# A change to a kernel

A Trainium2 kernel in raw Bass. Each change is traced through the code before it is run; then its result is given, and at the end why.

## The inputs

The reference program's inputs, by name, type and shape:

~~~text
x: float32 [12500, 96]
src: int32 [400000]
dst: int32 [400000]
edge_attr_16: float32 [400000, 16]
L0_gnn_W1: float32 [96, 96]
L0_gnn_att_src1: float32 [96]
L0_gnn_att_dst1: float32 [96]
L0_gnn_b1: float32 [96]
L0_gnn_W2: float32 [96, 96]
L0_gnn_att_src2: float32 [96]
L0_gnn_att_dst2: float32 [96]
L0_gnn_b2: float32 [96]
L0_gnn_gn_weight: float32 [96]
L0_gnn_gn_bias: float32 [96]
L0_gnn_gn_mean_scale: float32 [96]
~~~

## The kernel

This version passes the check below. Parts that the changes do not touch are left out, as marked.

~~~python
from contextlib import ExitStack
import concourse.bass as bass
from concourse import mybir
P = 128
C = 96
BLOCK = 125
BPW = 4
WIN = BLOCK * BPW
ROW = C + 3
SUMS = C + 2
STATE = C + 3
SLOPE_ATT = 0.2
# ... lines 13 to 17 left out
CT = 25
# ... lines 19 to 21 left out
W = 64
CE = CT * P
# ... lines 24 to 36 left out
HI = 50
KN = 2 * HI
CODE = JW * HI
SW = 32
# ... lines 41 to 44 left out
DW = 256
DB = 5
DCAP = DW * DB
DLOW = DCAP - 128
DMAX = DCAP + 64
# ... lines 50 to 54 left out
PAIRS = KN // 2
# ... lines 56 to 60 left out
I32 = mybir.dt.int32
BF16 = mybir.dt.bfloat16
U8 = mybir.dt.uint8
AX = mybir.AxisListType.X
# ... lines 65 to 67 left out
    def start(self, ins):
        ins.then_inc(self.sem, 1)
        self.n += 1
    def settle(self):
        self.eng.wait_ge(self.sem, self.turn + self.n)
    def link(self, ins):
        self.start(ins)
        self.settle()
# ... lines 76 to 82 left out
def gat_kernel(nc, x, src, dst, W1, as1, ad1, b1, W2, as2, ad2, b2, gn_w, gn_b, gn_ms, out):
    N = x.shape[0]
    E = src.shape[0]
    NW = N // WIN
    TILES = E // P
    NCH = TILES // CT
    NG = NCH * GROUPS
    assert N % WIN == 0 and E % P == 0 and x.shape[1] == C
    assert TILES % CT == 0 and NCH <= P
    FIRST_TAIL = HEAD_CHUNKS - 1
    TAIL_CHUNKS = NCH - FIRST_TAIL
# ... lines 94 to 96 left out
    assert NT <= COL_TILES and COL_TILES == COL_GROUPS * BLOCK and NB < NCH
    assert N == BLOCK * KN and BUILT >= HEAD_CHUNKS * CE and TAIL_CHUNKS >= RING + DB * BLOCK_TURNS
    def chunks_of(l):
        return NCH if l == 0 else TAIL_CHUNKS
    def first_of(l):
        return 0 if l == 0 else FIRST_TAIL
    with ExitStack() as ctx:
# ... lines 104 to 112 left out
        dst_pad = dram("dst_pad", [E + 2], I32)
        counts_d = dram("counts_d", [BLOCK, (DMAX + SW) * KN // 4])
        BXW = BPW * C
        acc = sb("acc", [P, N + W])
# ... lines 117 to 126 left out
        minus = sb("minus", [P, 2], I32)
# ... lines 128 to 137 left out
        first_i = sb("first_i", [P, NG], I32)
        first_f = sb("first_f", [P, NG])
        first_all = sb("first_all", [P, NG])
        viol = sb("viol", [P, 4])
        flag = sb("flag", [P, 1], I32)
        head_big = sb("head_big", [P, 1])
        flag_two = sb("flag_two", [P, 1], I32)
        head_viol = sb("head_viol", [1, 8])
        node_a = sb("node_a", [P, 2, KN])
# ... lines 147 to 149 left out
        offs = sb("offs", [1, RING, 16], I32)
        masked = sb("masked", [P, 3])
        t_int = sb("t_int", [P, RING, 4, P], I32)
# ... lines 153 to 159 left out
        arena = sb("arena", [P, 2 * CE])
        row_v, row_next = arena[:, 0:CE], arena[:, CE:2 * CE]
        fr = sb("fr", [P, 4])
        c_idx = sb("c_idx", [P, RING, CT], I32)
# ... lines 164 to 172 left out
        g_src = sb("g_src", [P, 1], I32)
        g_dst = sb("g_dst", [P, 1], I32)
        g_dstrow = sb("g_dstrow", [P, P], I32)
        g_sidx = sb("g_sidx", [P, 1], I32)
# ... lines 177 to 203 left out
        last_i = last_i.bitcast(I32)
        bins, oh_lo, oh_code, junk_b = parts(arena, 2 * SW * KN // 4, 2 * HALF * CODE // 2, 2 * HALF * CODE // 2, SW * KN // 4)
        bulk = parts(arena[:, 2 * SW * KN // 4:], *([COL_GROUPS * P] * 4))
        bulk_i = [bulk[k].bitcast(I32) for k in range(2)]
# ... lines 208 to 212 left out
        iota_wide_i = arena[:, 0:CODE].bitcast(I32)
        t_first, t_last, iota_wide, bases, carries = parts(spare, COL_TILES, COL_TILES, CODE, NB + 1, NB + 1)
        t_first, t_last, bases, carries = t_first.bitcast(I32), t_last.bitcast(I32), bases.bitcast(I32), carries.bitcast(I32)
# ... lines 216 to 223 left out
        counts = arena.bitcast(U8).rearrange("p (d k) -> p k d", k=KN)
# ... lines 225 to 247 left out
        pad_written firsts_in first_row first_spread check_in check_done centred square_used edges_done flag_psum flag_ready
        wt_psum wt_copied square_made var_ready std_ready acc_clear
# ... lines 250 to 252 left out
        prep_in prep_made turned idx_ready dl_ready expanded onehot_turned onehot_copied awin_split own_psum own_ready
        v_col v_turned local_ready ends_turned chains_ready chains_turned m_ready m_turned
        scored factor_ready scaled summed added
        tiles_in zero_filled flag_two_ready
# ... lines 257 to 268 left out
        either = [[sem(f"layer_{l}_{k}") for k in range(21)] for l in range(2)]
# ... lines 270 to 273 left out
        def since(eng, sem_, value):
            if not isinstance(value, int) or value > 0:
                eng.wait_ge(s[sem_] if isinstance(sem_, str) else sem_, value)
# ... lines 277 to 297 left out
        def over_first(eng, turn, chain=None, per_round=0):
# ... lines 299 to 308 left out
            for c in range(rounds * RING, NCH):
# ... lines 310 to 339 left out
                general(l)
        def window_starts(engine, c):
            _, starts = nc.values_load_multi_w_load_instructions(
                first_i[0:1, bass.ds(c * GROUPS, GROUPS)], engines=(engine,), min_val=0, max_val=N - 1,
                skip_runtime_bounds_check_because="the flag sends targets outside of the nodes and wider spans to the general path")
            return starts
        def of_window(ap, w):
            return ap[bass.ds(w * WIN, WIN), :].rearrange("(p b) c -> p b c", b=BPW)
        def cols(w):
            return bass.ds(w * WIN, WIN)
        x_loads = [(w, min(X_LOAD, NW - w)) for w in range(0, NW, X_LOAD)]
        block = ctx.enter_context(nc.Block())
        @block.sync
        def _(sp):
            def passed():
                sp.sem_inc(s["sp_passed"], 1)
            for k, (w, n) in enumerate(x_loads):
                sp.dma_start(big[0:BLOCK, w * BXW:(w + n) * BXW].rearrange("p (w c) -> p w c", c=BXW),
                             x[w * WIN:(w + n) * WIN, :].rearrange("(w p b) c -> p w (b c)", p=BLOCK, b=BPW)).then_inc(x_loaded[k], 16)
            def column(ap):
                return ap.rearrange("(c a) -> c a", a=1)
            for to, of in ((wraw[0:C, 0, :], W1), (wraw[0:C, 1, :], W2),
                           (avec[0:C, 0:1], column(as1)), (avec[0:C, 1:2], column(ad1)),
                           (avec[0:C, 2:3], column(as2)), (avec[0:C, 3:4], column(ad2)),
                           (gn[0:C, 0:1], column(b1)), (gn[0:C, 1:2], column(b2)),
                           (gn[0:C, 2:3], column(gn_w)), (gn[0:C, 3:4], column(gn_b)), (gn[0:C, 4:5], column(gn_ms))):
                sp.dma_start(to, of).then_inc(s["weights_in"], 16)
            by_tile = dst[0:BUILT].rearrange("(t a) -> a t", a=P)
            sp.dma_start(t_first[0:1, 0:NT], by_tile[0:1, :], allow_slow_non_contiguous=True).then_inc(s["tiles_in"], 16)
            sp.dma_start(t_last[0:1, 0:NT], by_tile[P - 1:P, :], allow_slow_non_contiguous=True).then_inc(s["tiles_in"], 16)
            by_group = dst.rearrange("(g a) -> a g", a=GT * P)
# ... lines 371 to 383 stand in the diff
                    sp.wait_ge(s["y_ready"], l * NW + w + 1)
                    passed()
                    sp.dma_start(y_d[l][:, cols(w)], Y[0:C, r, :]).then_inc(ring["y_written"][r], 16)
                    sp.wait_ge(s["tab_copied"], l * NW + w + 1)
                    passed()
                    sp.dma_start(of_window(table, w), tabs[0:BLOCK, r, :, :]).then_inc(ring["table_written"][r], 16)
                over(sp, NW, turn)
            def fast(l):
                count, base = chunks_of(l), first_of(l)
                def load_indices(i, r):
                    if not exists(count, i, r):
                        return
                    c = base + i * RING + r
                    q = l * NCH + i * RING + r
                    since(sp, "prep_made", q)
                    passed()
                    for k, (ap, shift) in enumerate(((src, 0), (dst_pad, 1), (dst_pad, 2), (dst_pad, 0))):
                        sp.dma_start(t_int[0:CT, r, k, :], ap[bass.ds(c * CE + shift, CE)].rearrange("(t p) -> t p", p=P)).then_inc(s["prep_in"], 16)
                def load_windows(i, r):
                    if not exists(count, i, r):
                        return
                    starts = window_starts(mybir.EngineType.SP, base + i * RING + r)
                    since(sp, "awin_split", l * NCH + i * RING + r + 1 - RING)
                    passed()
                    for k, first in enumerate(starts):
                        sp.dma_start(a_win[0:W, r, k, :], table[bass.ds(first, W), C + 1:ROW]).then_inc(ring["awin_in"][r], 16)
                def load_columns():
                    for k, ap in enumerate((src, dst)):
                        sp.dma_start(bulk_i[k][0:BLOCK, :].rearrange("p (g e) -> p g e", g=COL_GROUPS),
                                     ap[0:COL_TILES * P].rearrange("(g p e) -> p g e", p=BLOCK, e=P)).then_inc(s["cols_in"], 16)
                def flush(i, r):
                    if not exists(NB, i, r):
                        return
                    c = i * RING + r
                    sp.wait_ge(s["binned"], BT * (c + 1))
                    passed()
                    since(sp, "flushed", 16 * c)
                    passed()
                    _, (at,) = nc.values_load_multi_w_load_instructions(bases[0:1, bass.ds(c, 1)], engines=(mybir.EngineType.SP,), min_val=0, max_val=DMAX,
                        skip_runtime_bounds_check_because="the flag sends targets outside of the nodes and wider spans to the general path")
                    sp.dma_start(counts_d[:, bass.ds(at * (KN // 4), SW * KN // 4)], bins_w[0:BLOCK, r % 2, :]).then_inc(s["flushed"], 16)
                def load_head(b, u):
                    if u == 0:
                        sp.wait_ge(s["head_free"], b + 1)
                        passed()
                        sp.dma_start(arena[0:BLOCK, :], counts_d[:, bass.ds(b * (DW * KN // 4), DW * KN // 4)]).then_inc(s["counts_in"], 16)
                    first = H_PER_TURN * (u - HEAD_FIRST + 1)
                    for j in range(first, first + H_PER_TURN) if u > HEAD_FIRST - 2 else ():
                        if not 0 <= j < NW:
                            continue
                        if j >= HP:
                            sp.wait_ge(s["applied"], b * PAIRS + BPW // 2 * (j - HP + 1))
                        passed()
                        sp.dma_start(head_h[0:BLOCK, j % HP, :, :],
                                     table[0:N, :].rearrange("(p k) c -> p k c", k=KN)[:, j * BPW:(j + 1) * BPW, :]).then_inc(head_in[j % HP], 16)
                def turn(i, r, head=None):
                    load_indices(*step(i, r, 3))
                    load_windows(*step(i, r, 2))
                    if l == 0:
# ... lines 443 to 455 stand in the diff
                else:
                    sp.dma_start(node_a[0:BLOCK, 0, :], table[0:N, C + 1:C + 2].rearrange("(p k) c -> p (k c)", k=KN),
                                 allow_slow_non_contiguous=True).then_inc(s["node_in"], 16)
                    sp.dma_start(head_a[:, :, :], table[0:DCAP, C + 1:ROW].rearrange("(b p) c -> p b c", p=P),
                                 allow_slow_non_contiguous=True).then_inc(s["node_in"], 16)
                    over_tail(sp, turn)
            def general(l):
                all_landed(sp, "table_written", NW, l + 1)
                def make_state(w):
                    since(sp, g[l]["gi_written"], 16 * w)
                    passed()
                    sp.dma_start(g_init[0:BLOCK, :, :], of_window(table, w)).then_inc(g[l]["gi_in"], 16)
                    sp.wait_ge(g[l]["gi_ready"], w + 1)
                    passed()
                    sp.dma_start(of_window(state, w), g_init[0:BLOCK, :, :]).then_inc(g[l]["gi_written"], 16)
                make_state(0)
                with sp.Fori(1, NW) as w:
                    make_state(w)
                def tile(t):
                    since(sp, g[l]["e_scattered"], 16 * t)
                    passed()
                    sp.dma_start(g_src[:, :], src[bass.ds(t * P, P)].rearrange("(p a) -> p a", a=1)).then_inc(g[l]["e_src"], 16)
                    sp.dma_start(g_dst[:, :], dst[bass.ds(t * P, P)].rearrange("(p a) -> p a", a=1)).then_inc(g[l]["e_dst"], 16)
                    sp.dma_start(g_dstrow[:, :], dst[bass.ds(t * P, P)].rearrange("(a p) -> a p", a=1).to_broadcast([P, P])).then_inc(g[l]["e_dstrow"], 16)
                tile(0)
                with sp.Fori(1, TILES) as t:
                    tile(t)
                sp.wait_ge(g[l]["e_scattered"], 16 * TILES)
                def read_state(w):
                    since(sp, g[l]["gb_turned"], w)
                    passed()
                    sp.dma_start(g_init[0:BLOCK, :, :], of_window(state, w)).then_inc(g[l]["gb_in"], 16)
                read_state(0)
                with sp.Fori(1, NW) as w:
                    read_state(w)
                sp.wait_ge(g[l]["gb_copied"], NW)
            def load_inputs(l):
                all_landed(sp, "y_written", NW, l + 1)
                sp.wait_ge(s["edges_done"], l + 1)
                for row in range(2):
                    sp.dma_start(z_col[0:BLOCK, row, :], acc[C + row:C + row + 1, 0:N]).then_inc(s["z_moved"], 16)
                def load(i, r):
                    if not exists(NW, i, r):
                        return
                    w = i * RING + r
                    since(sp, "h_spread", l * NW + w + 1 - RING)
                    passed()
                    sp.dma_start(Y[0:C, r, :], y_d[l][:, cols(w)]).then_inc(ring["y_in"][r], 16)
                for r in range(RING):
                    load(0, r)
                sp.wait_ge(s["z_split"], l + 1)
                for k in range(PARTS):
# ... lines 508 to 517 stand in the diff
            load_inputs(0)
            store_windows(1)
            sp.wait_ge(s["flag_two_ready"], 1)
            unordered = sp.value_load(flag_two[0:1, 0:1], min_val=0, max_val=1)
            edges(sp, unordered, fast, general, 1)
            load_inputs(1)
            sp.wait_ge(s["gn_ready"], 2)
            def load_last(i, r):
                w = i * RING + r
                since(sp, "v_ready", w + 1 - RING)
                passed()
                sp.dma_start(res[0:C, r, :], y_d[0][:, cols(w)]).then_inc(ring["y_in"][r], 16)
                pi, pr = step(i, r, -RING)
                if exists(NW, pi, pr):
                    sp.wait_ge(ring["table_written"][pr], 16 * rounds_of(NW, 2, pi, pr))
                    passed()
                sp.dma_start(xout[0:BLOCK, r, :, :], of_window(x, w)).then_inc(ring["x_in"][r], 16)
            over(sp, NW, load_last)
        @block.gpsimd
        def _(pool):
            made = Chain(pool, s["own_pool"])
            made.link(pool.memset(ident[:, :], 0.0))
            made.link(pool.memset(ones[:, :], 1.0))
            made.link(pool.memset(zeros[:, :], 0.0))
            made.link(pool.memset(ones_b[:, :], 1.0))
            made.link(pool.affine_select(out=ident[:, :], in_=ident[:, :], compare_op=ALU.not_equal, fill=1.0, base=0,
                                         pattern=[[-1, P]], channel_multiplier=1))
            made.link(pool.affine_select(out=lower[:, :], in_=ones[:, :], compare_op=ALU.is_gt, fill=0.0, base=0,
                                         pattern=[[-1, P]], channel_multiplier=1))
            made.link(pool.memset(wext[:, :, :], 0.0))
            made.link(pool.memset(wext[C:C + 1, :, C:C + 1], 1.0))
            made.link(pool.memset(minus[:, :], -1))
# ... lines 550 to 555 left out
            pool.memset(acc[:, :], 0.0).then_inc(s["acc_clear"], 1)
            last_node = pool.to_reg(N - 1)
            def fast(l):
                def turn(i, r):
                    q = l * NCH + i * RING + r
# ... lines 561 to 595 left out
        def _(act):
            own = Chain(act, s["own_scalar"])
# ... lines 598 to 609 left out
            def fast(l):
                own = Chain(act, own_sems["scalar", "fast", l])
                count = chunks_of(l)
                def indices(i, r):
                    if not exists(count, i, r):
                        return
                    q = l * NCH + i * RING + r
                    act.wait_ge(s["turned"], q + 1)
                    own.link(act.activation(c_dl[:, r, :, :], psT[:, CT:3 * CT].rearrange("p (k t) -> p k t", k=2), ACT.Copy))
                    own.link(act.activation(chain_pen[0:1, r, :, :], psT[0:1, PENS:PENS + 2 * CT].rearrange("p (k t) -> p k t", k=2), ACT.Copy))
# ... lines 620 to 626 left out
                def own_scores(i, r, k):
                    if not exists(count, i, r):
                        return
                    q = l * NCH + i * RING + r
# ... lines 631 to 634 left out
                def clear(c, r):
                    since(act, "flushed", 16 * (c + 1))
                    since(act, "carried", c + 1)
                    act.activation(bins_w[0:BLOCK, r % 2, :], zeros[0:BLOCK, 0:1].to_broadcast([BLOCK, SW * KN // 4]), ACT.Copy).then_inc(s["bins_clear"], 1)
                def carry(i, r):
# ... lines 640 to 647 left out
                    act.activation(bins[0:BLOCK, r % 2, 0:KN], bins[0:BLOCK, 1 - r % 2, bass.ds(at * KN, KN)], ACT.Copy,
# ... lines 649 to 656 left out
                def no_edge(b, j):
                    act.wait_ge(s["counts_in"], 16 * (b + 1))
                    for h in range(2):
                        n = 2 * j + h
                        if n >= 2:
                            act.wait_ge(s["topped"], b * KN + 2 * (n - 1))
# ... lines 663 to 687 left out
                def turn(i, r, head=None):
                    q = l * NCH + i * RING + r
# ... lines 690 to 709 left out
                    own.link(act.activation(c_w[:, PAIR[r], :], c_s[:, 1, :], ACT.Exp))
# ... lines 711 to 717 left out
                if l == 0:
# ... lines 719 to 722 left out
                    over_first(act, turn, own, 3 * RING)
                else:
                    act.wait_ge(s["node_made"], 1)
                    over_tail(act, turn, own, 3 * RING)
                for k in range(GROUPS):
                    scale((count - 1) // RING, (count - 1) % RING, k)
            def general(l):
# ... lines 730 to 732 left out
                with act.Fori(0, NW) as w:
                    act.wait_ge(g[l]["gb_turned"], w + 1)
                    act.activation(acc[0:STATE - 1, cols(w)], psT[0:STATE - 1, 0:WIN], ACT.Copy).then_inc(g[l]["gb_copied"], 1)
            def finish(l):
                def bias(i, r):
# ... lines 738 to 741 left out
                    act.activation(acc[0:C, cols(w)], acc[0:C, cols(w)], ACT.Identity, bias=gn[0:C, l:l + 1],
# ... lines 743 to 750 left out
                def turn(i, r):
# ... lines 752 to 755 left out
                    act.activation(junk[0:C, PAIR[r], :], acc[0:C, cols(w)], ACT.Square, bias=stat[0:C, 8:9],
# ... lines 757 to 763 left out
                own.link(act.activation(stat[0:C, 8:9], win_sum[0:C, 0, 0:1], ACT.Copy, scale=-1.0 / WIN))
# ... lines 765 to 768 left out
            def affine(l, i, r):
                w = i * RING + r
                since(act, "y_ready" if l == 0 else "v_ready", (NW if l == 0 else 0) + w + 1 - RING)
                act.activation(lin[0:C, r, :], acc[0:C, cols(w)], ACT.Identity, bias=stat[0:C, 6:7], scale=stat[0:C, 5:6]).then_inc(s["lin_ready"], 1)
# ... lines 773 to 823 left out
        def _(pe):
# ... lines 825 to 841 left out
            def fast(l):
                count = chunks_of(l)
                def turn_indices(i, r):
                    if not exists(count, i, r):
                        return
                    q = l * NCH + i * RING + r
                    pe.wait_ge(s["prep_made"], q + 1)
# ... lines 849 to 855 left out
                def turn_onehot(i, r, k):
                    if not exists(count, i, r):
                        return
                    q = l * NCH + i * RING + r
# ... lines 860 to 865 left out
                def choose(i, r, k):
                    if not exists(count, i, r):
                        return
                    q = l * NCH + i * RING + r
# ... lines 870 to 882 left out
                def sum_windows(i, r, k):
                    if not exists(count, i, r):
                        return
                    q = l * NCH + i * RING + r
# ... lines 887 to 958 left out
                def turn(i, r, head=None):
                    q = l * NCH + i * RING + r
# ... lines 961 to 1055 left out
            pe.matmul(psE[0:1, 0:1], viol[0:NCH, 0:1], ones[0:NCH, 0:1], start=True, stop=True).then_inc(s["flag_psum"], 1)
# ... lines 1057 to 1059 left out
            finish(0)
            over(pe, NW, lambda i, r: project(1, i, r))
            pe.wait_ge(s["flag_two_ready"], 1)
            unordered = pe.value_load(flag_two[0:1, 0:1], min_val=0, max_val=1)
            edges(pe, unordered, fast, general, 1)
            finish(1)
            def last_turn(i, r):
                w = i * RING + r
                pe.wait_ge(s["v_ready"], w + 1)
                since(pe, "out_ready", w + 1 - 2)
                for b in range(BPW):
                    last = pe.transpose(bank_tab[PAIR[r]][0:BLOCK, b * C:(b + 1) * C], Y[0:C, r, b:WIN:BPW], ident[0:C, 0:C])
                last.then_inc(s["v_back"], 1)
            over(pe, NW, last_turn)
        @block.vector
        def _(dve):
            own = Chain(dve, s["own_vector"])
            link = own.link
            def split_in_parts(link, parts, whole, rest):
                link(dve.tensor_copy(parts[:, 0], whole))
                link(dve.tensor_tensor(rest, whole, parts[:, 0], ALU.subtract))
                link(dve.tensor_copy(parts[:, 1], rest))
                link(dve.tensor_tensor(parts[:, 2], rest, parts[:, 1], ALU.subtract))
            def fast(l):
                own = Chain(dve, own_sems["vector", "fast", l])
                link = own.link
                count, base = chunks_of(l), first_of(l)
                bld = Chain(dve, own_build)
                head_own = Chain(dve, own_head)
                def prepare(i, r):
                    if not exists(count, i, r):
# ... lines 1091 to 1097 stand in the diff
                    own.start(dve.tensor_copy(t_flt[0:CT, b, 0:2, :], t_int[0:CT, b, 0:2, :]))
                    link(dve.tensor_scalar(t_seg[0:CT, b, 0:2, :], t_flt[0:CT, b, 2:4, :], -BIG, None, ALU.mult))
                    to_end, to_start = t_seg[0:CT, b, 0, ::-1], t_seg[0:CT, b, 1, :]
                    own.start(dve.tensor_tensor_scan(t_seg[0:CT, b, 2, ::-1], to_end, to_end, 0.0, ALU.min, ALU.min))
                    link(dve.tensor_tensor_scan(t_seg[0:CT, b, 3, :], to_start, to_start, 0.0, ALU.min, ALU.min))
                    dve.sem_inc(s["prep_made"], 1)
                def localise(i, r):
                    if not exists(count, i, r):
                        return
                    c = base + i * RING + r
                    dve.wait_ge(s["idx_ready"], l * NCH + i * RING + r + 1)
                    by_group = c_dl[:, r, 0, :].rearrange("p (g t) -> p g t", g=GROUPS)
                    if l == 1 and isinstance(c, int) and c == FIRST_TAIL:
                        link(dve.tensor_scalar(c_s[:, 0, :], c_dl[:, r, 0, :], head_end, -OFF_CODE, ALU.is_lt, ALU.mult))
                        link(dve.tensor_tensor(c_dl[:, r, 0, :], c_dl[:, r, 0, :], c_s[:, 0, :], ALU.add))
                    dve.tensor_tensor(by_group, by_group, first_all[:, bass.ds(c * GROUPS, GROUPS)].unsqueeze(2).to_broadcast([P, GROUPS, GT]),
                                      ALU.subtract).then_inc(s["dl_ready"], 1)
                def expand(i, r):
                    if not exists(count, i, r):
                        return
                    q = l * NCH + i * RING + r
                    since(dve, "summed", q + 1 - RING)
                    dve.wait_ge(s["dl_ready"], q + 1)
                    dve.tensor_tensor(onehot[:, r, :, :], iota_bank.unsqueeze(1).to_broadcast([P, CT, W]),
                                      c_dl[:, r, 0, :].unsqueeze(2).to_broadcast([P, CT, W]), ALU.is_equal).then_inc(s["expanded"], 1)
                def split_windows(i, r):
                    if not exists(count, i, r):
                        return
                    dve.wait_ge(ring["awin_in"][r], 16 * GROUPS * rounds_of(NCH, l, i, r))
                    split_in_parts(link, a_parts[0:W, r, :, :, :].rearrange("p g s k -> p s g k"), a_win[0:W, r, :, :], a_rest[0:W, :, :])
                    dve.sem_inc(s["awin_split"], 1)
                def make_columns():
# ... lines 1130 to 1134 left out
                    bld.link(dve.tensor_scalar(d, a, 1.0 / KN, 0.5 / KN - 0.5, ALU.mult, ALU.add))
                    bld.link(dve.tensor_scalar(c, d, ROUND, None, ALU.add))
                    bld.link(dve.tensor_scalar(d, c, ROUND, None, ALU.subtract))
                    bld.link(dve.scalar_tensor_tensor(out=a, in0=d, scalar=-float(KN), in1=a, op0=ALU.mult, op1=ALU.add))
# ... lines 1139 to 1145 left out
                    bld.start(dve.tensor_reduce(masked[0:BLOCK, 2:3], c, AX, ALU.add))
# ... lines 1147 to 1183 left out
                def put(i, r, slot, at):
# ... lines 1185 to 1193 left out
                    place = bins[0:BLOCK, r % 2, bass.ds(at[slot] * KN, JW * KN)].rearrange("p (j n h) -> p j n h", n=2, h=HI)
                    new = bank_build[(BT * r + t) % 2][0:BLOCK, 0:2 * CODE].rearrange("p (n j h) -> p j n h", n=2, h=HI)
                    dve.tensor_tensor(place, new, place, ALU.add).then_inc(s["binned"], 1)
                def find_top(b, j):
                    for k in range(BPW * j, BPW * (j + 1)):
                        n = k // 2
                        dve.wait_ge(s["none_made"], b * KN + 2 * (n + 1))
                        if n > 0:
                            dve.wait_ge(s["topped"], b * KN + 2 * n)
# ... lines 1203 to 1208 left out
                def merge_top(b):
                    dve.wait_ge(s["topped"], b * KN + KN)
                    head_own.link(dve.tensor_copy(top[0:BLOCK, :], bank_top[:, 1, :]))
                    dve.tensor_tensor(top[0:BLOCK, :], bank_top[:, 0, :], top[0:BLOCK, :], ALU.min).then_inc(s["top_ready"], 1)
                def head_rows(b):
                    a_s, a_d = head_a[:, bass.ds(b * 2, 2), 0], head_a[:, bass.ds(b * 2, 2), 1]
                    dve.wait_ge(s["top_turned"], b + 1)
                    head_own.link(dve.tensor_reduce(mneg[:, :], head_turn, AX, ALU.min))
# ... lines 1217 to 1244 left out
                def head_work(head, at):
# ... lines 1246 to 1256 left out
                    if u == BLOCK_TURNS - 1 and at == 5:
                        dve.wait_ge(s["applied"], b * PAIRS + PAIRS)
                        place = acc[0:SUMS, bass.ds(b * DW, DW)]
                        head_own.link(dve.tensor_tensor(place, place, head_out[0:SUMS, :], ALU.add))
                        dve.sem_inc(s["head_free"], 1)
                def add_windows(i, r, starts):
                    if not exists(count, i, r):
                        return
                    q = l * NCH + i * RING + r
                    dve.wait_ge(s["summed"], q + 1)
                    for k, first in enumerate(starts):
                        if k == 0:
                            link(dve.tensor_tensor(acc[0:C + 1, bass.ds(first, 1)], acc[0:C + 1, bass.ds(first, 1)], bank_sum[PAIR[r]][0:C + 1, FACTOR:FACTOR + 1], ALU.mult))
                        link(dve.tensor_tensor(acc[0:SUMS, bass.ds(first, W)], acc[0:SUMS, bass.ds(first, W)],
                                               bank_sum[PAIR[r]][0:SUMS, k * W:(k + 1) * W], ALU.add))
                    dve.sem_inc(s["added"], 1)
                def turn(i, r, head=None):
                    q = l * NCH + i * RING + r
# ... lines 1275 to 1277 left out
                    dve.wait_ge(ring["gathered"][r], 16 * CT * rounds_of(NCH, l, i, r))
                    dve.wait_ge(s["own_psum"], (q + 1) * TURNS)
                    chosen = psT[:, 3 * CT:(3 + 2 * PARTS) * CT].rearrange("p (t s k) -> p t k s", s=PARTS, k=2)
                    link(dve.tensor_reduce(c_own[:, r, :, :], chosen, AX, ALU.add))
# ... lines 1282 to 1287 left out
                    own.start(dve.tensor_copy(fr[0:1, 0:1], chain[0:1, 1, CT:CT + 1]))
# ... lines 1289 to 1291 left out
                    own.start(dve.tensor_tensor_scan(chain[0:1, 0, CT - 1::-1], chain_pen[0:1, r, 0, ::-1], psH[0:1, HEAD + CT - 1:HEAD - 1:-1],
# ... lines 1293 to 1314 left out
                    own.start(dve.tensor_scalar(fr[0:1, 2:3], fr[0:1, 0:1], fr[0:1, 1:2], 0.0, ALU.subtract, ALU.min))
# ... lines 1316 to 1322 left out
                    own.start(dve.tensor_tensor(c_s[:, 0, :], c_q[:, 1, :], c_q[:, 2, :], ALU.subtract))
                    dve.tensor_tensor(c_s[:, 1, :], c_q[:, 0, :], c_q[:, 1, :], ALU.subtract)
                    own.settle()
# ... lines 1326 to 1333 left out
                            put(i, r, slot, at)
                    head_work(head, 4)
                    add_windows(*before, starts)
                    if l == 0:
                        for slot in range(5, BT):
                            put(i, r, slot, at)
                    head_work(head, 5)
                link(dve.memset(chain[0:1, 1, CT:CT + 1], -BIG))
                for r in range(2):
                    prepare(0, r)
                for r in range(2):
                    localise(0, r)
                all_landed(dve, "table_written", NW, l + 1)
                all_landed(dve, "y_written", NW, l + 1)
                link(dve.tensor_copy(iota_bank, iota[:, :]))
                if l == 0:
                    link(dve.tensor_copy(iota_code, iota_wide))
                    make_places()
                else:
                    dve.wait_ge(s["node_in"], 32)
                    link(dve.tensor_scalar(node_a[0:BLOCK, 1, :], node_a[0:BLOCK, 0, :], SLOPE_ATT, None, ALU.mult))
                    link(dve.memset(rmat[:, :, :], 0.0))
                    dve.sem_inc(s["node_made"], 1)
                    dve.sem_inc(s["head_free"], 1)
                for r in range(2):
                    expand(0, r)
                    split_windows(0, r)
                if l == 0:
                    link(dve.memset(seen[0:BLOCK, :, :], 0.0))
                    link(dve.memset(offs[0:1, 0, :], 0))
                    link(dve.tensor_copy(offs[0:1, 0, AT_PLACES + LATE:AT_PLACES + BT], t_first[0:1, 0:BT - LATE]))
# ... lines 1365 to 1370 stand in the diff
                add_windows(*last, window_starts(mybir.EngineType.DVE, base + count - 1))
                if l == 0:
                    dve.wait_ge(s["seen_ready"], NB)
                    link(dve.tensor_reduce(masked[0:BLOCK, 0:1], seen[0:BLOCK, 0, :], AX, ALU.add))
                    link(dve.tensor_reduce(masked[0:BLOCK, 1:2], seen[0:BLOCK, 1, :], AX, ALU.add))
                    link(dve.tensor_tensor(masked[0:BLOCK, 0:1], masked[0:BLOCK, 0:1], masked[0:BLOCK, 1:2], ALU.subtract))
                    link(dve.scalar_tensor_tensor(out=masked[0:BLOCK, 0:1], in0=masked[0:BLOCK, 2:3], scalar=1.0 / OFF_TILE, in1=masked[0:BLOCK, 0:1], op0=ALU.mult, op1=ALU.add))
                    dve.sem_inc(s["seen_summed"], 1)
                    dve.wait_ge(s["flag_psum"], 2)
                    link(dve.tensor_scalar(flag_two[0:1, :], psH[0:1, SEEN:SEEN + 1], float(COL_TILES * P), None, ALU.not_equal))
                dve.sem_inc(s["edges_done"], 1)
            def general(l):
                own = Chain(dve, own_sems["vector", "general", l])
                link = own.link
                def make_state(w):
                    dve.wait_ge(g[l]["gi_in"], 16 * w + 16)
                    link(dve.tensor_tensor(g_alph[0:BLOCK, :], g_init[0:BLOCK, :, C + 1], g_init[0:BLOCK, :, C + 2], ALU.add))
                    dve.scalar_tensor_tensor(out=g_init[0:BLOCK, :, C + 1], in0=g_alph[0:BLOCK, :], scalar=SLOPE_ATT, in1=g_alph[0:BLOCK, :],
                                             op0=ALU.mult, op1=ALU.max).then_inc(g[l]["gi_ready"], 1)
                make_state(0)
                with dve.Fori(1, NW) as w:
                    own.enter(w - 1, 1)
                    make_state(w)
                own.leave(NW - 1)
                def tile(t):
                    dve.wait_ge(g[l]["e_dst"], 16 * t + 16)
                    dve.wait_ge(g[l]["e_dstrow"], 16 * t + 16)
                    since(dve, g[l]["e_scattered"], 16 * t)
                    link(dve.tensor_copy(g_c[:, 0:1], g_dst[:, :]))
                    link(dve.tensor_copy(g_tmp[:, :], g_dstrow[:, :]))
                    link(dve.tensor_scalar(g_eq[:, :], g_tmp[:, :], g_c[:, 0:1], None, ALU.is_equal))
                    link(dve.tensor_tensor(g_tmp[:, :], g_eq[:, :], lower[:, :], ALU.mult))
                    link(dve.tensor_reduce(g_c[:, 1:2], g_tmp[:, :], AX, ALU.add))
# ... lines 1404 to 1412 left out
                    link(dve.tensor_reduce(g_c[:, 6:7], g_tmp[:, :], AX, ALU.max))
# ... lines 1414 to 1423 left out
                with dve.Fori(1, TILES) as t:
                    own.enter(t - 1, 12)
                    tile(t)
                own.leave(TILES - 1)
# ... lines 1428 to 1432 left out
            def finish(l):
                def add(i, r):
# ... lines 1435 to 1438 left out
                    dve.tensor_tensor(acc[0:C, cols(w)], acc[0:C, cols(w)], lin[0:C, r, :], ALU.add).then_inc(s["norm_ready"], 1)
                def turn(i, r):
# ... lines 1441 to 1445 left out
                    dve.tensor_tensor(acc[0:C, cols(w)], acc[0:C, cols(w)], bank_z[PAIR[r]][0:C, 0:WIN], ALU.mult).then_inc(s["both_made"], 1)
# ... lines 1447 to 1456 left out
                link(dve.tensor_reduce(stat[0:C, 0:1], win_sum[0:C, 0, :], AX, ALU.add))
                link(dve.tensor_reduce(stat[0:C, 2:3], win_sum[0:C, 1, :], AX, ALU.add))
# ... lines 1459 to 1471 left out
            def variance(k):
# ... lines 1473 to 1476 left out
                link(dve.tensor_reduce(xs[0:BLOCK, 0, blocks], squares[0:BLOCK, at:at + n * BXW].rearrange("p (b c) -> p b c", c=C), AX, ALU.add))
                dve.sem_inc(s["square_used"], 1)
            for k, (w, n) in enumerate(x_loads):
# ... lines 1480 to 1482 left out
                link(dve.tensor_reduce(xs[0:BLOCK, 3, blocks], xw, AX, ALU.add))
# ... lines 1484 to 1488 left out
            dve.tensor_scalar(xs[0:BLOCK, 1, :], xs[0:BLOCK, 0, :], 1.0 / C, EPS, ALU.mult, ALU.add).then_inc(s["var_ready"], 1)
            dve.wait_ge(s["std_ready"], 1)
            link(dve.reciprocal(xs[0:BLOCK, 3, :], xs[0:BLOCK, 2, :]))
            def first_turn(i, r):
                w = i * RING + r
                since(dve, "xt_done", w + 1 - RING)
                dve.scalar_tensor_tensor(out=xn[0:BLOCK, r, :, :], in0=big[0:BLOCK, bass.ds(w * BXW, BXW)].rearrange("p (b c) -> p b c", c=C), scalar=0.0,
                                         in1=xs[0:BLOCK, 3, bass.ds(w * BPW, BPW)].unsqueeze(2).to_broadcast([BLOCK, BPW, C]), op0=ALU.max, op1=ALU.mult).then_inc(s["xn_ready"], 1)
            over(dve, NW, first_turn)
            dve.wait_ge(s["tiles_in"], 32)
            ends = t_last[0:1, BT - 1:NT - 1:BT]
            own.start(dve.tensor_scalar(head_viol[0:1, 0:1], t_last[0:1, NT - 1:NT], float(DMAX), None, ALU.is_gt))
            own.start(dve.tensor_scalar(head_viol[0:1, 1:2], t_last[0:1, NT - BT - 1:NT - BT], float(DLOW - SW), None, ALU.is_lt))
            own.start(dve.tensor_scalar(head_viol[0:1, 2:3], t_first[0:1, BT - 1:BT], float(SW - JW), None, ALU.is_gt))
            own.start(dve.tensor_tensor(viol_row[0:1, 0:NT], t_last[0:1, 0:NT], t_first[0:1, 0:NT], ALU.subtract))
            link(dve.tensor_tensor(viol_row[0:1, NT:NT + NB - 1], t_first[0:1, 2 * BT - 1:NT:BT], ends, ALU.subtract))
            own.start(dve.tensor_scalar(viol_row[0:1, 0:NT], viol_row[0:1, 0:NT], float(JW), None, ALU.is_ge))
            link(dve.tensor_scalar(viol_row[0:1, NT:NT + NB - 1], viol_row[0:1, NT:NT + NB - 1], float(SW - JW), None, ALU.is_gt))
            own.start(dve.tensor_reduce(head_viol[0:1, 3:4], viol_row[0:1, 0:NT + NB - 1], AX, ALU.add))
            dve.wait_ge(s["firsts_in"], 32)
            dve.tensor_copy(last_f[0:1, :], last_i[0:1, :])
            link(dve.tensor_copy(first_f[0:1, :], first_i[0:1, :]))
            own.start(dve.tensor_scalar(head_viol[0:1, 6:7], first_f[0:1, 0:1], 0.0, None, ALU.is_lt))
            link(dve.tensor_scalar(head_viol[0:1, 7:8], last_f[0:1, NG - 1:NG], float(N - 1), None, ALU.is_gt))
            dve.sem_inc(s["first_row"], 1)
            at_end, at_tail = first_f[0:1, HEAD_CHUNKS * GROUPS:HEAD_CHUNKS * GROUPS + 1], first_f[0:1, FIRST_TAIL * GROUPS:FIRST_TAIL * GROUPS + 1]
            own.start(dve.tensor_scalar(head_viol[0:1, 4:5], at_end, float(DCAP), None, ALU.is_gt))
            link(dve.tensor_tensor(head_viol[0:1, 5:6], at_tail, at_end, ALU.is_ge))
            link(dve.tensor_tensor(last_f[0:1, :], last_f[0:1, :], first_f[0:1, :], ALU.subtract))
            link(dve.tensor_scalar(last_f[0:1, :], last_f[0:1, :], float(W), None, ALU.is_ge))
# ... lines 1519 to 1527 stand in the diff
            own.start(dve.tensor_scalar(flag[0:1, :], viol[0:1, 2:3], 0.5, None, ALU.is_ge))
            link(dve.tensor_scalar(flag_two[0:1, :], viol[0:1, 2:3], 0.5, None, ALU.is_ge))
            dve.sem_inc(s["flag_ready"], 1)
            dve.wait_ge(s["first_spread"], 1)
            for at in range(0, NG, 512):
                width = min(512, NG - at)
# ... lines 1534 to 1540 stand in the diff
            finish(0)
            def second_turn(i, r):
                w = i * RING + r
                dve.wait_ge(s["lin_ready"], w + 1)
                d = RING
                if exists(NW, *step(i, r, -d)):
                    dve.wait_ge(s["projected"], NW + w + 1 - d)
                    pi, pr = step(i, r, -d)
                    dve.wait_ge(ring["y_written"][pr], 16 * rounds_of(NW, 1, pi, pr))
                dve.scalar_tensor_tensor(out=Y[0:C, r, :], in0=lin[0:C, r, :], scalar=SLOPE_ACT, in1=lin[0:C, r, :],
                                         op0=ALU.mult, op1=ALU.max).then_inc(s["y_ready"], 1)
                dve.tensor_scalar(acc[0:SUMS, cols(w)], ident[0:SUMS, 0:1].to_broadcast([SUMS, WIN]), 0.0, None, ALU.mult)
            over(dve, NW, second_turn)
            unordered = dve.value_load(flag_two[0:1, 0:1], min_val=0, max_val=1)
            edges(dve, unordered, fast, general, 1)
            finish(1)
            def last_turn(i, r):
                w = i * RING + r
                dve.wait_ge(s["lin_ready"], w + NW + 1)
                dve.wait_ge(ring["y_in"][r], 16 * rounds_of(NW, 2, i, r))
                link(dve.tensor_tensor(res[0:C, r, :], lin[0:C, r, :], res[0:C, r, :], ALU.add))
                since(dve, "v_back", w + 1 - RING)
                dve.scalar_tensor_tensor(out=Y[0:C, r, :], in0=res[0:C, r, :], scalar=SLOPE_ACT, in1=res[0:C, r, :],
                                         op0=ALU.mult, op1=ALU.max).then_inc(s["v_ready"], 1)
                add_x(*step(i, r, -1))
            def add_x(i, r):
                if not exists(NW, i, r):
                    return
                dve.wait_ge(s["v_back"], i * RING + r + 1)
                dve.wait_ge(ring["x_in"][r], 16 * rounds_of(NW, 0, i, r))
                dve.tensor_tensor(xout[0:BLOCK, r, :, :], bank_tab[PAIR[r]][0:BLOCK, 0:BXW].rearrange("p (b c) -> p b c", b=BPW),
                                  xout[0:BLOCK, r, :, :], ALU.add).then_inc(s["out_ready"], 1)
            over(dve, NW, last_turn, own, RING)
            add_x((NW - 1) // RING, (NW - 1) % RING)
_INS = ["x", "src", "dst", "L0_gnn_W1", "L0_gnn_att_src1", "L0_gnn_att_dst1", "L0_gnn_b1", "L0_gnn_W2", "L0_gnn_att_src2",
# ... lines 1576 to 1591 left out
~~~

## The check

Each version is built for the chip and then run in the instruction-level simulator with its race detector on. The run must end, and the outputs must be finite and agree with the reference within bounds. A version can fail by a data race, a semaphore race, a deadlock, NaN or inf, wrong values, a read of memory that it has not written, or a refusal by the build. The simulator fills memory that was never written with NaN and refuses most reads of bytes that still belong to an earlier tile. The race detector takes semaphore waits and drains, with what follows from them, as order. Queue order serves between TensorE's matmuls and transposes, except in the row-tile case below; on another engine it does not order a compute instruction's write after an earlier compute instruction's read, whatever the distance. It also counts as data races, when nothing orders them, two engines on one PSUM bank and 32-partition quadrant, reads included; two matmuls from different row tiles of one tiling mode into one bank and quadrant; and two Pool instructions in which different Q7 cores both read or both write the same 16 partitions, the cores being counted from each operand's start partition. A wait on an engine's compute instruction covers its earlier compute instructions. Most reads of SBUF or PSUM bytes last written under another tensor's name are refused, padding included.

## Change 1, to the kernel above

~~~diff
--- before.py
+++ after.py
@@ -371,13 +371,11 @@
             sp.dma_start(first_i[0:1, :], by_group[0:1, :], allow_slow_non_contiguous=True).then_inc(s["firsts_in"], 16)
             sp.dma_start(last_i[0:1, :], by_group[GT * P - 1:GT * P, :], allow_slow_non_contiguous=True).then_inc(s["firsts_in"], 16)
             sp.wait_ge(s["consts_made"], 1)
-            sp.dma_start(dst_pad[1:E + 1].rearrange("(p a) -> p a", p=P), dst.rearrange("(p a) -> p a", p=P)).then_inc(s["pad_written"], 16)
-            sp.dma_start(dst_pad[0:1].rearrange("(p a) -> p a", p=1), minus[0:1, 0:1]).then_inc(s["pad_written"], 16)
-            sp.dma_start(dst_pad[E + 1:E + 2].rearrange("(p a) -> p a", p=1), minus[0:1, 1:2]).then_inc(s["pad_written"], 16)
+            sp.dma_start(row_v[0:NCH, :].bitcast(I32), dst.rearrange("(c e) -> c e", e=CE)).then_inc(s["check_in"], 16)
+            sp.dma_start(row_next[0:NCH - 1, 0:1].bitcast(I32), dst[CE:E].rearrange("(c e) -> c e", e=CE)[:, 0:1],
+                         allow_slow_non_contiguous=True).then_inc(s["check_in"], 16)
+            sp.dma_start(row_next[NCH - 1:NCH, 0:1].bitcast(I32), dst[E - 1:E].rearrange("(p a) -> p a", p=1)).then_inc(s["check_in"], 16)
             sp.dma_start(table[N:N + W, :], zeros[0:W, 0:ROW]).then_inc(s["pad_written"], 16)
-            sp.wait_ge(s["pad_written"], 64)
-            sp.dma_start(row_v[0:NCH, :].bitcast(I32), dst_pad[0:E].rearrange("(c e) -> c e", e=CE)).then_inc(s["check_in"], 16)
-            sp.dma_start(row_next[0:NCH, :].bitcast(I32), dst_pad[1:E + 1].rearrange("(c e) -> c e", e=CE)).then_inc(s["check_in"], 16)
             def store_windows(l):
                 def turn(i, r):
                     w = i * RING + r
@@ -443,13 +441,37 @@
                         flush(*step(i, r, -1))
                     elif head:
                         load_head(*head)
+                def load_first(c):
+                    since(sp, "prep_made", c)
+                    sp.dma_start(t_int[0:CT, c, 0, :], src[c * CE:(c + 1) * CE].rearrange("(t p) -> t p", p=P)).then_inc(s["prep_in"], 16)
+                    for k in (1, 2):
+                        sp.dma_start(t_int[0:CT, c, k, :], dst[c * CE + k - 1:(c + 1) * CE + k - 1].rearrange("(t p) -> t p", p=P)).then_inc(s["prep_in"], 16)
+                    if c > 0:
+                        sp.dma_start(t_int[0:CT, c, 3, :], dst[c * CE - 1:(c + 1) * CE - 1].rearrange("(t p) -> t p", p=P)).then_inc(s["prep_in"], 16)
+                    else:
+                        sp.dma_start(t_int[1:CT, 0, 3, :], dst[P - 1:CE - 1].rearrange("(t p) -> t p", p=P)).then_inc(s["prep_in"], 16)
+                        sp.dma_start(t_int[0:1, 0, 3, 1:P], dst[0:P - 1].rearrange("(t p) -> t p", t=1)).then_inc(s["prep_in"], 16)
+                        sp.dma_start(t_int[0:1, 0, 3, 0:1], minus[0:1, 0:1]).then_inc(s["prep_in"], 16)
                 for c in range(3):
-                    load_indices(0, c)
+                    if l == 0:
+                        load_first(c)
+                    else:
+                        load_indices(0, c)
                 if l == 0:
                     load_columns()
                 all_landed(sp, "table_written", NW, l + 1)
+                if l == 0:
+                    sp.wait_ge(s["pad_written"], 16)
                 for c in range(2):
                     load_windows(0, c)
+                if l == 0:
+                    sp.dma_start(dst_pad[1:E + 1].rearrange("(p a) -> p a", p=P), dst.rearrange("(p a) -> p a", p=P)).then_inc(s["pad_written"], 16)
+                    sp.dma_start(dst_pad[0:1].rearrange("(p a) -> p a", p=1), minus[0:1, 0:1]).then_inc(s["pad_written"], 16)
+                    sp.dma_start(dst_pad[E + 1:E + 2].rearrange("(p a) -> p a", p=1), minus[0:1, 1:2]).then_inc(s["pad_written"], 16)
+                    sp.wait_ge(s["acc_clear"], 1)
+                    sp.dma_start(counts_d[:, DLOW * KN // 4:DCAP * KN // 4], acc[0:BLOCK, 0:(DCAP - DLOW) * KN // 4]).then_inc(s["zero_filled"], 16)
+                    sp.wait_ge(s["pad_written"], 64)
+                    sp.wait_ge(s["zero_filled"], 16)
                 if l == 0:
                     over_first(sp, turn)
                     sp.wait_ge(s["flushed"], 16 * NB)
@@ -508,10 +530,7 @@
                     for z in range(2):
                         sp.dma_start(z_rows[k:k + 1, z, :], z_parts[0:BLOCK, k, z, :]).then_inc(s["z_back"], 16)
                 over(sp, NW, lambda i, r: load(*step(i, r, RING)))
-            sp.wait_ge(s["acc_clear"], 1)
-            sp.dma_start(counts_d[:, DLOW * KN // 4:DCAP * KN // 4], acc[0:BLOCK, 0:(DCAP - DLOW) * KN // 4]).then_inc(s["zero_filled"], 16)
             store_windows(0)
-            sp.wait_ge(s["zero_filled"], 16)
             sp.wait_ge(s["flag_ready"], 1)
             unordered = sp.value_load(flag[0:1, 0:1], min_val=0, max_val=1)
             edges(sp, unordered, fast, general, 0)
@@ -1091,7 +1110,7 @@
                         return
                     q = l * NCH + i * RING + r
                     b = r
-                    dve.wait_ge(s["prep_in"], 64 * (q + 1))
+                    dve.wait_ge(s["prep_in"], 64 * (q + 1) + 32)
                     since(dve, "turned", q + 1 - RING)
                     at = t_int[0:CT, b, 1:2, :].to_broadcast([CT, 2, P])
                     link(dve.tensor_tensor(t_flt[0:CT, b, 2:4, :], at, t_int[0:CT, b, 2:4, :], ALU.not_equal))
@@ -1365,6 +1384,7 @@
                     make_columns()
                 last = (count - 1) // RING, (count - 1) % RING
                 if l == 0:
+                    dve.wait_ge(s["zero_filled"], 16)
                     over_first(dve, turn, own, 32 * RING)
                 else:
                     over_tail(dve, turn, own, 31 * RING, head_own, 14)
@@ -1519,9 +1539,10 @@
             link(dve.tensor_reduce(viol[0:1, 1:2], last_f[0:1, :], AX, ALU.add))
             link(dve.tensor_reduce(viol[0:1, 3:4], head_viol[0:1, 0:8], AX, ALU.add))
             link(dve.tensor_tensor(viol[0:1, 1:2], viol[0:1, 1:2], viol[0:1, 3:4], ALU.add))
-            dve.wait_ge(s["check_in"], 32)
-            link(dve.tensor_tensor(row_v[0:NCH, :], row_v[0:NCH, :].bitcast(I32), row_next[0:NCH, :].bitcast(I32), ALU.is_gt))
-            link(dve.tensor_reduce(viol[0:NCH, 0:1], row_v[0:NCH, :], AX, ALU.add))
+            dve.wait_ge(s["check_in"], 48)
+            own.start(dve.tensor_tensor(row_next[0:NCH, 1:CE], row_v[0:NCH, 0:CE - 1].bitcast(I32), row_v[0:NCH, 1:CE].bitcast(I32), ALU.is_gt))
+            link(dve.tensor_tensor(row_next[0:NCH, 0:1], row_v[0:NCH, CE - 1:CE].bitcast(I32), row_next[0:NCH, 0:1].bitcast(I32), ALU.is_gt))
+            link(dve.tensor_reduce(viol[0:NCH, 0:1], row_next[0:NCH, :], AX, ALU.add))
             dve.sem_inc(s["check_done"], 1)
             dve.wait_ge(s["flag_psum"], 1)
             link(dve.tensor_tensor(viol[0:1, 2:3], psE[0:1, 0:1], viol[0:1, 1:2], ALU.add))
@@ -1534,7 +1555,6 @@
                 link(dve.tensor_copy(first_all[:, at:at + width], [psD, psZ][at // 512][:, 0:width]))
             link(dve.memset(head_big[:, :], BIG))
             dve.wait_ge(s["acc_clear"], 1)
-            dve.wait_ge(s["zero_filled"], 16)
             unordered = dve.value_load(flag[0:1, 0:1], min_val=0, max_val=1)
             edges(dve, unordered, fast, general, 0)
             dve.sem_inc(s["flag_two_ready"], 1)
~~~

### Trace

1. Hunks in order.
 - SP start: the `dst_pad` writes leave. `row_v` loads from `dst`. Column 0 of `row_next` gets two small loads. `check_in` goes from 32 to 48. The zero rows `table[N:N+W]` are stored with no wait here.
 - SP `fast`: a new `load_first` serves chunks 0 to 2 of layer 0. There is a wait for `pad_written` 16 before the windows. Then come the `dst_pad` writes, the zero fill of `counts_d` from `acc`, and waits for 64 and 16.
 - SP main: the old zero fill and its wait are removed.
 - DVE `prepare`: the wait becomes `64 * (q + 1) + 32`.
 - DVE `fast`: a `zero_filled` wait before `over_first`.
 - DVE check: two compares into `row_next`, then a reduce.
 - DVE main: the `zero_filled` wait is removed.

2. Order check, shapes. `row_v[0:NCH, :]` has 3200 columns from `dst` as (c e). `dst[CE:E]` viewed with e=3200 has NCH-1 rows, and column 0 gives [NCH-1, 1], matching `row_next[0:NCH - 1, 0:1]`. The strided load has `allow_slow_non_contiguous`. The last row takes `dst[E - 1:E]`, [1, 1]. All three add 16, so 48 is the exact total.

3. Order check, values. The first compare puts dst[j] > dst[j+1] for j = 0..3198 of a row into columns 1..3199. The second compares the row's last element with the next row's first. In row NCH-1 it compares dst[E-1] with itself, giving 0. Only the old -1 > dst[0] comparison is lost; `first_f[0:1, 0:1]` below 0 covers a negative first target. Every column of `row_next` is written before the reduce.

4. Does `own.start` followed by `link` leave a DVE hazard? The first writes columns 1.. of `row_next` and reads `row_v`. The second reads `row_v` column 3199 and `row_next` column 0, and writes column 0. They share only reads. `link` settles on the count of both, so the reduce is ordered. The column 0 compare is in place on the same element, one 4-byte word each. Both inputs start at partition 0.

5. Arena reuse. The loads of `row_v` and `row_next` still stand behind `consts_made`. The removed `pad_written` wait brought only DMA completions, not another engine's progress. `load_columns` overwrites the arena only after SP waits for `flag_ready`, which DVE raises after the reduce. Closed.

6. `load_first` contents. The old table is `dst_pad` shifts 1, 2, 0 for k = 1, 2, 3, with dst_pad[j] = dst[j-1]: dst+0, dst+1, dst-1. New: k=1 is `dst[c*CE:]`, k=2 starts at c*CE+1, and k=3 for c > 0 starts at c*CE-1. For c=0, partitions 1..24 take dst[127:3199], 3072 = 24*128 elements. Element (t, p) should be dst[128t+p-1], and at t=1, p=0 that is dst[127], correct. Partition 0 takes dst[0:127] in columns 1..127, and column 0 takes -1 from `minus`, made before `consts_made` if that increment (left out) follows the printed memset, as the old code required too. The four slices of slot 0 are all written before use.

7. `prep_in` counts. Chunk 0 has 1+2+3 = 6 DMAs, 96. Chunks 1 and 2 add 64 each: 160, 224. DVE waits 96, 160, 224 for q=0, 1, 2. Chunk 3 through `load_indices` reaches 288 = 64*4+32. At q=NCH the total so far is 64*NCH+32, and the first tail chunk brings 64*(NCH+1)+32, as waited. If layer 0 goes general, `flag_two` was set with the same condition and layer 1 is general too, so the +32 is never missed.

8. Could another chunk's increments meet a `prep_in` wait? `load_first(1)` waits for `prep_made` 1 and `load_first(2)` for 2. Each raise follows the DVE wait for the chunk before it, so only one chunk is in flight. No semaphore race.

9. `pad_written`. Only the zero-row store has incremented when SP waits 16; the next three DMAs are issued after it. The wait for 64 is the full total. `load_indices` first reads `dst_pad` inside `over_first` (chunk 3), after that wait on the same issuing engine. Layer 1 is later still.

10. Who reads `table[N:N+W]`? `load_windows` may reach there, and SP waits 16 first. Pool gathers were formerly ordered after the zero rows, because SP waited for 64 before any table store. Now they wait for `table_written`, not for the pad store itself. The gather's real rows stay below N. Whether its access pattern names the whole table, and how the detector counts that, stands in left-out lines. This stays a risk, not a finding.

11. Zero fill. 128*100/4 = 3200 columns of `acc`, behind `acc_clear`. Who writes `acc` while the DMA reads? In `fast(0)` the printed DVE writes are in `add_windows`, called in turns and after the loop, and DVE now waits `zero_filled` 16 before `over_first`. `head_work` writes `acc` only in layer 1. Printed ACT writes to `acc` belong to `general` and `finish`, the latter after the edges. In the general branch no fill is issued and none is waited for.

12. Fill against `flush`: both write `counts_d`. SP waits `zero_filled` 16 before `over_first`, where every flush is issued. The order holds.

13. Deadlock? SP reaches the fill after `prep_made` 2, `table_written`, `pad_written` and `acc_clear`. DVE gives `prep_made` 2 from its first two `prepare` calls, before anything that needs windows. Its `split_windows` needs `awin_in`, issued by SP before the fill. `make_columns` needs `cols_in`, issued earlier. Pool's memset of `acc` precedes its `fast`. SP does not need a DVE turn before it fills, so no cycle forms.

14. New SP waits have no `passed()` behind them. Printed code also issues DMAs straight after a wait, as with `consts_made` and `edges_done`; `passed()` only increments `sp_passed`. The ordering of these DMAs rests on the waits themselves: as the Trainium skill's DMA page states, a full completion count means the data has landed.

15. Weighing. Counts, shapes, contents and both moved transfers close. The riskiest new access is the zero fill reading `acc` inside `fast`, closed by `dve.wait_ge(s["zero_filled"], 16)` before `over_first`. The residue is the pad rows against a gather that might name the whole table. The forecast is a pass.

Verdict before the run: it passes the check (chance of passing: 80 in 100).

### Result

The version passed the check. It also gave the right result on a Trainium2 chip.

## Why change 1 passed

A near version failed with a semaphore race:

~~~text
SemaphoreRace: DVE (I-18142) waits for semaphore $149 prep_in >= 96, which can be met by SP (I-216) (incremented it to 16), SP (I-217) (incremented it to 32), SP (I-218) (incremented it to 48), SP (I-219) (incremented it to 64), SP (I-220) (incremented it to 80), SP (I-221) (incremented it to 96) and also by SP (I-221) (incremented it to 96), SP (I-222) (incremented it to 112), SP (I-223) (incremented it to 128), SP (I-224) (incremented it to 144), SP (I-225) (incremented it to 160), SP (I-226) (incremented it to 176): on hardware the wait may pass after either.
~~~

From that version to this one:

~~~diff
--- before.py
+++ after.py
@@ -443,4 +443,5 @@
                         load_head(*head)
                 def load_first(c):
+                    since(sp, "prep_made", c)
                     sp.dma_start(t_int[0:CT, c, 0, :], src[c * CE:(c + 1) * CE].rearrange("(t p) -> t p", p=P)).then_inc(s["prep_in"], 16)
                     for k in (1, 2):
~~~

The place that could most easily have broken is the `prep_in` count. `load_first(0)` issues six DMAs (`src`, two for k in 1 and 2, three for slice 3), 6 * 16 = 96. Chunks 1 and 2 issue four each, which makes 160 and 224. `dve.wait_ge(s["prep_in"], 64 * (q + 1) + 32)` asks for 96, 160 and 224.

Those numbers alone are not enough. The skill's DMA page says each DMA raises its semaphore engine by engine as data lands, and that two DMAs in flight on one semaphore can fill each other's count. The rule that decides is therefore that chunk c+1 may not be issued before either all of chunk c's increments have come or DVE has passed the wait for chunk c. `since(sp, "prep_made", c)` enforces it: DVE raises `prep_made` only after that wait.

The near version lacks exactly this line. Its message names DVE's wait for 96 as met by I-216 to I-221, the six DMAs of chunk 0, and also by increments running on to I-226. By count, I-222 to I-225 are likely chunk 1 and I-226 the first of chunk 2. The kernel before the change had the same guard in `load_indices`, as `since(sp, "prep_made", q)`.

The extra 32 stays right later: chunk 3 brings 224 + 64 = 288 = 64 * 4 + 32.

The trace in hindsight. The forecast was right. Steps 7 and 8 decided it: 96, 160, 224 and 288 recount correctly, and step 8 names the very line that the near version lacks. Step 10 rested on left-out gather lines; the run shows no race between the pad rows and the gathers for this build. Step 11 looked only at printed writers of `acc`; the result settles that no unseen one clashes with the zero fill in the simulator. Step 6 leaned on the left-out increment of `consts_made`. Step 14's doubt about waits without `passed()` is also settled for the check. The general path was reasoned about in step 7; the printed result does not show whether it was run.

To carry over. When a loader with a different number of DMAs per chunk replaces another on one counting semaphore, check both the new totals and that each chunk's first DMA still waits until the consumer has passed the wait for the chunk before, or at least until all increments of that earlier chunk have come.
